# A change to a kernel

A Trainium2 kernel in raw Bass. Each change is traced through the code before it is run; then its result is given, and at the end why.

## The inputs

From the reference program:

~~~python
kernel_name = 'mk_adaln_d1_jaxref_r4_2e6611'
~~~

The reference program's inputs, by name, type and shape:

~~~text
L0_attn_x: float32 [16, 512, 256]
L0_attn_qkv_w: float32 [768, 256]
L0_attn_qkv_b: float32 [768]
L0_attn_proj_w: float32 [256, 256]
L0_attn_proj_b: float32 [256]
L0_ffn_gate_kernel: float32 [256, 16]
L0_ffn_gate_bias: float32 [16]
L0_ffn_w_gate: float32 [16, 256, 128]
L0_ffn_w_up: float32 [16, 256, 128]
L0_ffn_w_down: float32 [16, 128, 256]
L0_ffn_sw_gate: float32 [256, 256]
L0_ffn_sw_up: float32 [256, 256]
L0_ffn_sw_down: float32 [256, 256]
L0_c: float32 [16, 256]
L0_wmod: float32 [256, 1536]
~~~

## The kernel

This version passes the check below. Parts that the changes do not touch are left out, as marked.

~~~python
from contextlib import ExitStack
import numpy as np
import concourse.bass as bass
from concourse import mybir
F32 = mybir.dt.float32
F32R = mybir.dt.float32r
BF16 = mybir.dt.bfloat16
ALU = mybir.AluOpType
ACT = mybir.ActivationFunctionType
AX = mybir.AxisListType
P = 128
NB, N, C = 16, 512, 256
H, HD = 16, 16
HALF = HD // 2
E, M = 16, 128
SLOTS = E + 2
TT = N // P
CT = C // P
Q4 = H // 4
LN_EPS = 1e-5
TOPK_EPS = 1e-20
ROUTE_SCALE = 2.5
GATE_MIN = 0.25
SM_SCALE = float(HD) ** -0.5
CONST_DMAS = 11
SENTINEL = -3.0e38
Q_PART = (0, 0, 1, 1, 0, 2)
K_PART = (0, 1, 0, 1, 2, 0)
GROUPS = len(Q_PART)
ROWS = GROUPS * HD
SHIFT_ROWS = 2
SA, CA, GA, GPB, SB, CB, GB = range(0, 14, 2)
MODS = 14
PAIRS = H * TT // 2
RING = PAIRS + 2
TILES = H * TT
GRP = TILES // 4
LN_STEPS = 3 * TT + 1
ROPE_STEPS = 12
PART_STEPS = 8
NORM_STEPS = 4
RT_STEPS = 32
STACK_DMAS = 2 * 2 * GROUPS
SHARED = SLOTS - E
MAX_SLOTS = range(1, 8)
EXP_GROUPS = {8: 4, 9: 3, 10: 3, 11: 3, 12: 3}
FOLDED = 2
FOLD_SLOTS = MAX_SLOTS[:-1]
ROWS_SLOT = MAX_SLOTS[-1] + 1
FOLD_STEPS = 5
LOAD_X = 3
LN1_STATS, LN1_ROWS, LN1_TURN, LN1_SPLIT = 9, 10, 11, 12
TAIL = 13
VW = HD + 1
def build(nc, x, cT, wmod, wqkv, qkb, vb, pw, pb, gk, gb, wffn, cosT, sinT, ident_in, tri_in, out):
    ctx = ExitStack()
    with ctx:
        def sb(name, shape, dt=F32):
            return ctx.enter_context(nc.sbuf_tensor(name, shape, dt))
        def sem(name):
            return ctx.enter_context(nc.semaphore(name))
# ... lines 62 to 67 left out
        pw_s = sb("pw_s", [P, Q4, C])
# ... lines 69 to 86 left out
        on = sb("on", [P, Q4, N])
# ... lines 88 to 91 left out
        hf = sb("hf", [P, CT, N])
        h_hi = sb("h_hi", [P, CT, N], F32R)
        h_lo = sb("h_lo", [P, CT, N], F32R)
# ... lines 95 to 106 left out
        cd = nc.dram_tensor("combine_rows", [E, N], F32, kind="Internal").ap()
        S4 = ctx.enter_context(nc.psum_tensor("S4", [P, 4, N], F32))
        S = [S4[:, i, :] for i in range(4)]
        G = ctx.enter_context(nc.psum_tensor("G", [P, N], F32))
        U = ctx.enter_context(nc.psum_tensor("U", [P, N], F32))
        Y = [ctx.enter_context(nc.psum_tensor(f"Y{i}", [P, N], F32)) for i in range(2)]
        O = S[3]
# ... lines 114 to 128 left out
        def cut(*shape):
            n = int(np.prod(shape))
            v = scratch[:, at[0]:at[0] + n]
            at[0] += n
            names = "abc"[:len(shape)]
            return v.rearrange(f"p ({' '.join(names)}) -> p {' '.join(names)}",
                               **dict(zip(names[1:], shape[1:]))) if len(shape) > 1 else v
# ... lines 136 to 148 left out
        def upper(ap):
            return ap.bitcast(BF16)[:, 1::2]
# ... lines 151 to 159 left out
        s_xres = sem("s_xres")
        s_ln1, s_ln2 = sem("s_ln1"), sem("s_ln2")
        s_rstd1, s_rstd2 = sem("s_rstd1"), sem("s_rstd2")
        s_ht1, s_ht2 = sem("s_ht1"), sem("s_ht2")
        s_he1, s_he2 = sem("s_he1"), sem("s_he2")
        s_hs1 = sem("s_hs1")
        s_hh2, s_hs2 = sem("s_hh2"), sem("s_hs2")
        s_qk = sem("s_qk")
        s_v = sem("s_v")
        s_vb = sem("s_vb")
        s_rope = sem("s_rope")
        s_pa = sem("s_pa")
        s_pp = sem("s_pp")
# ... lines 173 to 182 left out
        s_nm = sem("s_nm")
        s_pj = sem("s_pj")
        s_ae = sem("s_ae")
# ... lines 186 to 201 left out
        s_ye = sem("s_ye")
# ... lines 203 to 206 left out
        def later(b):
            return not isinstance(b, int) or b > 0
# ... lines 209 to 233 left out
        def maxima_of(e):
            own = [item for item in ring_of[e] if item not in folded.get(e, [])]
            return own[0:2] + [("fold", e - 1)] * (e - 1 in folded) + own[2:]
# ... lines 237 to 251 left out
        def _(sp):
            def load_cb(f, x):
                if x < 3:
                    last = max(k for k in range(E) if k % 3 == x)
                    if later(f):
                        sp.wait_ge(s_fp, 2 * SLOTS * (f - 1) + 2 * (SHARED + last) + 1)
                else:
                    sp.wait_ge(s_fp, 2 * SLOTS * f + 2 * (SHARED + x - 3) + 1)
                sp.dma_start(cb[:, x % 3, :], cd[x, :].partition_broadcast(P)).then_inc(s_cb[x % 3], 16)
            def shift_rows(b, half):
                sp.wait_ge(s_rd, ring_dve * b + nth[ring_at[("rows", half)]])
                for part in range(SHIFT_ROWS):
                    dst = qs[ROWS + part:ROWS + part + 1, half * 8:half * 8 + 8, :] \
                        .rearrange("o h n -> o (h n)").rearrange("o (r q) -> o r q", q=P)
                    sp.dma_start(dst, mT[:, half, part, :]).then_inc(s_mrow[half], 16)
            def stack(n, t):
                for r in range(2):
                    sp.wait_ge(s_pp, PART_STEPS * n + 4 * t + 3 + r)
                    for g in range(GROUPS):
                        row = g * HD + r * HALF
                        dst = (qs, ks)[t][row:row + HALF, :, :]
                        src = parts[t][:, (Q_PART, K_PART)[t][g], r, :]
                        sp.dma_start(dst, src).then_inc(s_stk, 16)
            def load_x_ln(b, first):
                if first:
                    sp.wait_ge(s_ht1, 2)
                else:
                    sp.wait_ge(s_x2, 16 * b)
                    sp.nop(nofuse=True)
                sp.dma_start(xa[:, :, :], x_t[b + 1]).then_inc(s_xln, 16)
            def load_x_res(b, last):
                if last:
                    sp.wait_ge(s_x2, 16 * b)
                    sp.nop(nofuse=True)
                else:
                    sp.wait_ge(s_ht1, 2 * b + 4)
                    sp.nop(nofuse=True)
                sp.dma_start(xa[:, :, :], x_t[b]).then_inc(s_xres, 16)
            def store(f):
                sp.wait_ge(s_ya, 2 * f + 4)
                sp.nop(nofuse=True)
                sp.dma_start(out_t[f], x2[:, :, :]).then_inc(s_out, 16)
            def keep_residual(b, first):
                if first:
                    sp.wait_ge(s_wlo, 2 * SLOTS)
                else:
                    sp.wait_ge(s_out, 16 * b)
                    sp.nop(nofuse=True)
                sp.wait_ge(s_rs, 2 * b + 2)
                sp.dma_start(x2[:, :, :], xa[:, :, :]).then_inc(s_x2, 16)
            def combine_rows(b):
                sp.wait_ge(s_ce, b + 1)
                sp.nop(nofuse=True)
                for i in range(3):
                    if later(b):
                        sp.wait_ge(s_cb[i], 16 * cb_uses[i] * b)
                        sp.nop(nofuse=True)
                sp.dma_start(cd, nrm[0:E, :]).then_inc(s_cdw, 16)
                sp.wait_ge(s_cdw, 16 * b + 16)
                sp.nop(nofuse=True)
                for x in range(3):
                    load_cb(b, x)
            def iteration(b, first=False, last=False):
                f = b - 1
                for e in range(0 if first else 1, SLOTS):
# ... lines 317 to 324 left out
                    elif 3 <= e + 1 < E:
                        load_cb(f, e + 1)
                    if e == LOAD_X and not last:
                        load_x_ln(b, first)
                    if e == LN1_TURN:
                        load_x_res(b, last)
                    if e == TAIL and not last:
                        stack(b + 1, 0)
                    if e == TAIL + 2 and not last:
                        stack(b + 1, 1)
                combine_rows(b)
                if not first:
                    store(f)
                keep_residual(b, first)
            sp.dma_start(xa[:, :, :], x_t[0]).then_inc(s_xln, 16)
# ... lines 340 to 360 left out
        def _(pool):
            def combine(f, e):
                pool.wait_ge(s_fd, 2 * SLOTS * f + 2 * e + 1)
                if e < SHARED:
                    pool.nop(nofuse=True)
                    pool.tensor_scalar(ff[:, e % 2, :], ff[:, e % 2, :], 0.5, None,
                                       ALU.mult).then_inc(s_fp, 1)
                else:
                    x = e - SHARED
                    pool.wait_ge(s_cb[x % 3], 16 * cb_uses[x % 3] * f + 16 * (x // 3 + 1))
                    pool.tensor_tensor(ff[:, e % 2, :], ff[:, e % 2, :], cb[:, x % 3, :],
                                       ALU.mult).then_inc(s_fp, 1)
            def in_low(f, e):
                pool.wait_ge(s_ih, SLOTS * f + e + 1)
                if e or later(f):
                    pool.wait_ge(s_dn, SLOTS * f + e)
                pool.tensor_tensor(in_lo[:, :], ff[:, e % 2, :], in_hi[:, :].bitcast(F32),
                                   ALU.subtract).then_inc(s_fp, 1)
            def remainders(n, t, which):
                for r in range(2):
                    k = PART_STEPS * n + 4 * t + 2 * which + r
                    pool.wait_ge(s_pa, k + 1)
                    dst = rope_a[r] if which == 0 else parts[t][:, 2, r, :]
                    pool.tensor_tensor(dst, rope_a[r], parts[t][:, which, r, :], ALU.subtract).then_inc(s_pp, 1)
            def rstd(n, s_ln, ve, r, s_r):
                pool.wait_ge(s_ln, LN_STEPS * n + 2 * TT + 1)
                pool.tensor_tensor(r[:, :], ve[:, :], mhalf[:, :], ALU.pow).then_inc(s_r, 1)
            def h_low(b):
                for c in range(CT):
                    pool.wait_ge(s_hh2, 2 * b + c + 1)
                    pool.tensor_tensor(h_lo[:, c, :], hf[:, c, :], h_hi[:, c, :].bitcast(F32),
                                       ALU.subtract).then_inc(s_hs2, 1)
            def weights_lo(e):
                pool.wait_ge(s_whi, 2 * e + 1)
                st = stage[e % 2]
                pool.tensor_tensor(wgu_lo[:, e, :, :, :].rearrange("p a c m -> p (a c m)"), st[:, 0:512],
                                   wgu_hi[:, e, :, :, :].rearrange("p a c m -> p (a c m)").bitcast(F32),
                                   ALU.subtract).then_inc(s_wlo, 1)
                pool.wait_ge(s_whi, 2 * e + 2)
                pool.tensor_tensor(wd_lo[:, e, :], st[:, 512:768],
                                   wd_hi[:, e, :].bitcast(F32), ALU.subtract).then_inc(s_wlo, 1)
            def iteration(b, first=False, last=False):
                f = b - 1
                for e in range(0 if first else 1, SLOTS):
                    if first:
                        weights_lo(e)
                    if e == SLOTS - 1:
                        h_low(b)
                    if not first:
                        combine(f, e)
                    if not last:
                        if e == LN1_ROWS:
                            rstd(b + 1, s_ln1, ve1, rstd1, s_rstd1)
                        if e == TAIL:
                            remainders(b + 1, 0, 0)
                        if e == TAIL + 2:
                            remainders(b + 1, 1, 1)
                    if not first:
                        in_low(f, e)
                    if not last:
                        if e == TAIL:
                            remainders(b + 1, 0, 1)
                        if e == TAIL + 1:
                            remainders(b + 1, 1, 0)
                    if e == TAIL + 1:
                        rstd(b, s_ln2, ve2, rstd2, s_rstd2)
                combine(b, 0)
                in_low(b, 0)
            pool.wait_ge(s_pre, 1)
            rstd(0, s_ln1, ve1, rstd1, s_rstd1)
            for t in range(2):
                remainders(0, t, 0)
                remainders(0, t, 1)
            iteration(0, first=True)
            with pool.Fori(1, NB - 1) as b:
                iteration(b)
            iteration(NB - 1, last=True)
# ... lines 438 to 441 left out
        def _(act):
            def mod(b, k):
                return modB[:, bass.ds(b * MODS + k, 1)]
            def gate_tanh(f, e):
                act.wait_ge(s_g, SLOTS * f + e + 1)
                if e >= 2 or later(f):
                    act.wait_ge(s_fp, 2 * SLOTS * f + 2 * e - 2)
                act.activation(ff[:, e % 2, :], G[:, :], ACT.Tanh, scale=0.5).then_inc(s_th, 1)
            def in_high(f, e):
                act.wait_ge(s_fd, 2 * SLOTS * f + 2 * e + 2)
                if e or later(f):
                    act.wait_ge(s_dn, SLOTS * f + e)
                act.activation(in_hi[:, :], ff[:, e % 2, :], ACT.Copy).then_inc(s_ih, 1)
            def copy_pair(b, e, j):
                slot = FOLD_SLOTS.index(e)
                i = ring_at[folded[e][j]]
                act.wait_ge(s_smx, RING * b + i + 1)
                if slot >= 2:
                    act.wait_ge(s_fo, steps_of_folds * b + FOLD_STEPS * (slot - 2) + 1)
                lo = 2 if i % 2 == 0 else 0
                act.activation(tiles_b[slot % 2][:, 2 * j:2 * j + 2, :], S4[:, lo:lo + 2, :],
                               ACT.Copy).then_inc(s_ra, 1)
            def exp_group(b, g):
                for j in range(4):
                    s = 4 * g + j
                    act.wait_ge(s_st, TILES * b + s + 1)
                    if j == 0 and g >= 2:
                        act.wait_ge(s_pv, GRP * b + g - 1)
                    act.activation(pt[:, g % 2, j, :], S[s % 3], ACT.Exp, scale=SM_SCALE).then_inc(s_ex, 1)
            def h_evac(n, banks, s_ht, s_he, scale, bias):
                for c in range(CT):
                    act.wait_ge(s_ht, 2 * n + 2)
                    act.activation(hf[:, c, :], banks[c], ACT.Identity, scale=mod(n, scale + c),
                                   bias=mod(n, bias + c)).then_inc(s_he, 1)
            def part_copies(n, t, which):
                for r in range(2):
                    if which == 0:
                        act.wait_ge(s_rope, ROPE_STEPS * n + 6 * t + 3 * (r + 1))
                    else:
                        act.wait_ge(s_pp, PART_STEPS * n + 4 * t + r + 1)
                    act.activation(parts[t][:, which, r, :], rope_a[r], ACT.Copy).then_inc(s_pa, 1)
            def proj_evac(b):
                for c in range(CT):
                    act.wait_ge(s_pj, 2 * b + c + 1)
                    act.activation(hf[:, c, :], S[2 + c], ACT.Identity, scale=mod(b, GA + c),
                                   bias=mod(b, GPB + c)).then_inc(s_ae, 1)
            def logits_copy(b):
                act.wait_ge(s_lg, 2 * b + 1)
                act.copy(nrm[0:E, :], S[2][0:E, :]).then_inc(s_la, 1)
            def router_tanh(b):
                act.wait_ge(s_lg, 2 * b + 2)
                if later(b):
                    act.wait_ge(s_rt, RT_STEPS * b)
                act.activation(rv[:, :, :].rearrange("p t e -> p (t e)"), S[3][:, 0:TT * E], ACT.Tanh,
                               scale=0.5).then_inc(s_la, 1)
            def combine_copy(f):
                act.wait_ge(s_ct, f + 1)
                act.copy(nrm[0:E, :], S[0][0:E, :]).then_inc(s_ce, 1)
            def y_evac(f):
                act.wait_ge(s_dn, SLOTS * (f + 1))
                for c in range(CT):
                    act.activation(hf[:, c, :], Y[c][:, :], ACT.Copy, scale=mod(f, GB + c)).then_inc(s_ye, 1)
            def h_high(b, first):
                act.wait_ge(s_he2, 2 * b + 2)
                if not first:
                    act.wait_ge(s_u, SLOTS * b)
                for c in range(CT):
                    act.activation(h_hi[:, c, :], hf[:, c, :], ACT.Copy).then_inc(s_hh2, 1)
            def weights_hi(e):
                act.wait_ge(s_stage[e % 2], 16 * (e // 2 + 1))
                st = stage[e % 2]
                act.activation(wgu_hi[:, e, :, :, :].rearrange("p a c m -> p (a c m)"), st[:, 0:512],
                               ACT.Copy).then_inc(s_whi, 1)
                act.activation(wd_hi[:, e, :], st[:, 512:768], ACT.Copy).then_inc(s_whi, 1)
            def iteration(b, first=False, last=False):
                f = b - 1
                for e in range(0 if first else 1, SLOTS):
# ... lines 519 to 528 left out
                    for j in range(len(folded.get(e, []))):
                        copy_pair(b, e, j)
                    for g in gs[1:3] if e == LN1_TURN else gs[0:3]:
                        exp_group(b, g)
                    if e == TAIL and not last:
                        part_copies(b + 1, 0, 0)
                    if e == TAIL + 2 and not last:
                        part_copies(b + 1, 1, 1)
                    if e == TAIL + 2:
                        h_evac(b, S[2:4], s_ht2, s_he2, CB, SB)
                    if e == SLOTS - 1:
                        h_high(b, first)
                    if not first:
                        in_high(f, e)
                    if e == TAIL + 3:
                        logits_copy(b)
                    for g in gs[3:]:
                        exp_group(b, g)
                    if e == TAIL:
                        if not last:
                            part_copies(b + 1, 0, 1)
                        proj_evac(b)
                    if e == TAIL + 1 and not last:
                        part_copies(b + 1, 1, 0)
                    if e == TAIL + 3:
                        router_tanh(b)
                if not first:
                    y_evac(f)
                gate_tanh(b, 0)
                combine_copy(b)
                in_high(b, 0)
            act.wait_ge(s_const, 16 * CONST_DMAS)
            act.activation(c_tanh, c_raw, ACT.Tanh, scale=0.5).then_inc(s_cact, 1)
            act.wait_ge(s_pre, PRE_STEPS)
            h_evac(0, S[0:2], s_ht1, s_he1, CA, SA)
            for t in range(2):
                part_copies(0, t, 0)
                part_copies(0, t, 1)
            iteration(0, first=True)
            with act.Fori(1, NB - 1) as b:
                iteration(b)
            iteration(NB - 1, last=True)
            for e in range(1, SLOTS):
                gate_tanh(NB - 1, e)
                in_high(NB - 1, e)
            y_evac(NB - 1)
        @block.tensor
        def _(pe):
            def split_mm(out_ap, w_hi, w_lo, x_hi, x_lo, first, last):
                pe.matmul(out_ap, w_hi, x_hi, start=first, stop=False)
                pe.matmul(out_ap, w_hi, x_lo, start=False, stop=False)
                return pe.matmul(out_ap, w_lo, upper(x_hi), start=False, stop=last)
            def gate(f, e, turned=False):
                if e == 0:
                    pe.wait_ge(s_hs2, 2 * f + 2)
                if e or later(f):
                    pe.wait_ge(s_fd, 2 * SLOTS * f + 2 * e - 1)
                if e == LN1_TURN and turned:
                    pe.wait_ge(s_he1, 2 * f + 6)
                for c in range(CT):
                    mm = split_mm(G[:, :], wgu_hi[:, e, 0, c, :], wgu_lo[:, e, 0, c, :],
                                  h_hi[:, c, :], h_lo[:, c, :], c == 0, c == CT - 1)
                mm.then_inc(s_g, 1)
            def up(f, e):
                if e or later(f):
                    pe.wait_ge(s_fd, 2 * SLOTS * f + 2 * e)
                for c in range(CT):
                    mm = split_mm(U[:, :], wgu_hi[:, e, 1, c, :], wgu_lo[:, e, 1, c, :],
                                  h_hi[:, c, :], h_lo[:, c, :], c == 0, c == CT - 1)
                mm.then_inc(s_u, 1)
            def down(f, e, halves=range(CT)):
                for c in halves:
                    if c == 0:
                        pe.wait_ge(s_ih, SLOTS * f + e + 1)
                        pe.wait_ge(s_fp, 2 * SLOTS * f + 2 * e + 2)
                    mm = split_mm(Y[c][:, :], wd_hi[:, e, c * P:(c + 1) * P], wd_lo[:, e, c * P:(c + 1) * P],
                                  in_hi[:, :], in_lo[:, :], e == 0, e == SLOTS - 1)
                    if c == CT - 1:
                        mm.then_inc(s_dn, 1)
            def max_item(b, item):
                kind, k = item
# ... lines 610 to 623 left out
                if kind == "pair":
                    for j in range(2):
                        h, q = divmod(2 * k + j, TT)
                        mm = pe.matmul(banks[j], qs[0:ROWS, h, q * P:(q + 1) * P], ks[0:ROWS, h, :],
                                       start=True, stop=True)
                    mm.then_inc(s_smx, 1)
                else:
                    pe.wait_ge(s_mm, 4 * b + 2 * k + 2)
                    for part in range(2):
                        mm = pe.transpose(S[3].bitcast(BF16)[0:32, part * P:(part + 1) * P],
                                          m12[:, k, part, :], ident_b[:, :])
                    mm.then_inc(s_smx, 1)
            def scores_times_v(b, g):
                quad, kt = divmod(g, TT)
                if g == 0:
                    pe.wait_ge(s_mrow[0], 32 * b + 32)
                    pe.wait_ge(s_rd, ring_dve * (b + 1) - 2)
                if quad == 2 and kt == 0:
                    pe.wait_ge(s_mrow[1], 32 * b + 32)
                for j in range(4):
                    s, h = 4 * g + j, 4 * quad + j
                    if s >= 3:
                        pe.wait_ge(s_ex, TILES * b + s - 2)
                    elif s == 2:
                        pe.wait_ge(s_rd, ring_dve * (b + 1) - 1)
                    pe.matmul(S[s % 3], ks[0:ROWS + SHIFT_ROWS, h, kt * P:(kt + 1) * P],
                              qs[0:ROWS + SHIFT_ROWS, h, :], start=True, stop=True).then_inc(s_st, 1)
                    if g and j % 2:
                        times_v(b, g - 1, range(j - 1, j + 1))
            def times_v(b, g, heads=range(4)):
                quad, kt = divmod(g, TT)
                if g == 0 and 0 in heads:
                    pe.wait_ge(s_rd, ring_dve * (b + 1))
                if kt == 0 and quad and 0 in heads:
                    pe.wait_ge(s_nm, NORM_STEPS * Q4 * b + NORM_STEPS * (quad - 1) + 1)
                for j in heads:
                    h = 4 * quad + j
                    pe.wait_ge(s_ex, TILES * b + 4 * g + j + 1)
                    mm = pe.matmul(O[32 * j:32 * j + 32, :], v_s[:, kt, h * VW:h * VW + 32], pt[:, g % 2, j, :],
                                   start=(kt == 0), stop=(kt == TT - 1))
                if 3 in heads:
                    mm.then_inc(s_pv, 1)
            def h_transposes(src, banks, s_ht):
                for c in range(CT):
                    for t in range(TT):
                        mm = pe.transpose(banks[c][:, t * P:(t + 1) * P], src[:, t, c * P:(c + 1) * P], ident[:, :])
                    mm.then_inc(s_ht, 1)
            def qk(n, t):
                if t == 0:
                    pe.wait_ge(s_hs1, 4 * n + 4)
                else:
                    pe.wait_ge(s_rope, ROPE_STEPS * n + 6)
                for r in range(2):
                    col = (2 * t + r) * P
                    for c in range(CT):
                        mm = split_mm(S[r], wqkv_hi[:, c, col:col + P], wqkv_lo[:, c, col:col + P],
                                      h1_hi[:, c, :], h1_lo[:, c, :], c == 0, c == CT - 1)
                    mm.then_inc(s_qk, 1)
            def v_proj(n):
                pe.wait_ge(s_rope, ROPE_STEPS * n + 12)
                for t in range(TT):
                    o = S[t // 2][:, (t % 2) * C:(t % 2 + 1) * C]
                    tok = slice(t * P, (t + 1) * P)
                    for c in range(CT):
                        pe.matmul(o, h1_hi[:, c, tok], wqkv_hi[:, c, 2 * C:], start=(c == 0), stop=False)
                        pe.matmul(o, h1_lo[:, c, tok], wqkv_hi[:, c, 2 * C:], start=False, stop=False)
                        mm = pe.matmul(o, upper(h1_hi[:, c, tok]), wqkv_lo[:, c, 2 * C:],
                                       start=False, stop=(c == CT - 1))
                    if t % 2:
                        mm.then_inc(s_v, 1)
            def projection(b):
                pe.wait_ge(s_nm, NORM_STEPS * Q4 * (b + 1))
                for c in range(CT):
                    for quad in range(Q4):
                        mm = pe.matmul(S[2 + c], pw_s[:, quad, c * P:(c + 1) * P], on[:, quad, :],
                                       start=(quad == 0), stop=(quad == Q4 - 1))
                    mm.then_inc(s_pj, 1)
            def back_transposes(src, banks, s_t):
                for t in range(TT):
                    for c in range(CT):
                        o = (t % 2) * C + c * P
                        mm = pe.transpose(banks[t // 2][:, o:o + P], src[:, c, t * P:(t + 1) * P], ident[:, :])
                    if t % 2:
                        mm.then_inc(s_t, 1)
            def logits(b):
                pe.wait_ge(s_he2, 2 * b + 2)
                for c in range(CT):
                    mm = pe.matmul(S[2][0:E, :], gk_s[:, c, :], hf[:, c, :], start=(c == 0), stop=(c == CT - 1))
                mm.then_inc(s_lg, 1)
            def logit_transposes(b):
                pe.wait_ge(s_la, 2 * b + 1)
                pe.nop(nofuse=True)
                for t in range(TT):
                    mm = pe.transpose(S[3][:, t * E:(t + 1) * E], nrm[0:E, t * P:(t + 1) * P], ident[0:E, 0:E])
                mm.then_inc(s_lg, 1)
            def combine_transposes(f):
                pe.wait_ge(s_rt, RT_STEPS * (f + 1))
                for t in range(TT):
                    mm = pe.transpose(S[0][0:E, t * P:(t + 1) * P], comb[:, t, :], ident[:, :])
                mm.then_inc(s_ct, 1)
            def iteration(b, first=False, last=False):
                f = b - 1
                for e in range(0 if first else 1, SLOTS):
# ... lines 727 to 740 left out
                    for item in items[0:1]:
                        max_item(b, item)
                    if e == TAIL:
                        times_v(b, GRP - 1)
                        if not last:
                            qk(b + 1, 0)
                    if e == TAIL + 1 and not last:
                        qk(b + 1, 1)
                    if not first:
                        up(f, e)
                    if e == TAIL + 2 and not last:
                        v_proj(b + 1)
                    for item in items[1:2]:
                        max_item(b, item)
                    for g in gs[1:2]:
                        scores_times_v(b, g)
                    if not first:
                        down(f, e - 1, range(CT)[0:1])
                    if e == TAIL + 3:
                        logits(b)
                    for item in items[2:3]:
# ... lines 762 to 765 left out
                        down(f, e - 1, range(CT)[1:])
                    for item in items[3:]:
                        max_item(b, item)
                    for g in gs[3:]:
                        scores_times_v(b, g)
                    if e == TAIL:
                        projection(b)
                    if e == TAIL + 1:
                        pe.wait_ge(s_ae, 2 * b + 2)
                        back_transposes(hf, S[2:4], s_at)
                    if e == TAIL + 2:
                        pe.wait_ge(s_ln2, LN_STEPS * (b + 1))
                        h_transposes(hft, S[2:4], s_ht2)
                    if e == TAIL + 3:
                        logit_transposes(b)
                if not first:
# ... lines 782 to 789 left out
            def y_back(f, combines):
                pe.wait_ge(s_ce, combines)
                pe.wait_ge(s_ye, 2 * f + 2)
                back_transposes(hf, S[0:2], s_yt)
            pe.wait_ge(s_wmod, 16)
            pe.wait_ge(s_pre, SILU_STEPS)
            for k in range(6 * CT):
                for c in range(CT):
                    mm = pe.matmul(S[2][:, k * NB:(k + 1) * NB], wmod_v[:, c, k * P:(k + 1) * P],
                                   c_silu[:, c * NB:(c + 1) * NB], start=(c == 0), stop=(c == CT - 1))
            mm.then_inc(s_modp, 1)
            pe.wait_ge(s_ln1, LN_STEPS)
            h_transposes(xa, S[0:2], s_ht1)
# ... lines 803 to 818 left out
        def _(dve):
            def gated(f, e):
                dve.wait_ge(s_th, SLOTS * f + e + 1)
                dve.scalar_tensor_tensor(ff[:, e % 2, :], ff[:, e % 2, :], 1.0, G[:, :], ALU.add,
                                         ALU.mult).then_inc(s_fd, 1)
            def times_up(f, e):
                dve.wait_ge(s_u, SLOTS * f + e + 1)
                dve.wait_ge(s_fp, 2 * SLOTS * f + 2 * e + 1)
                dve.tensor_tensor(ff[:, e % 2, :], ff[:, e % 2, :], U[:, :], ALU.mult).then_inc(s_fd, 1)
# ... lines 828 to 863 left out
            def split_maxima(b, half):
                m = mx[:, 32 * half:32 * half + 32]
                dve.tensor_copy(m12[:, half, 0, :], m).then_inc(s_mm, 1)
                dve.wait_ge(s_mm, 4 * b + 2 * half + 1)
                dve.tensor_tensor(m12[:, half, 1, :], m, m12[:, half, 0, :], ALU.subtract).then_inc(s_mm, 1)
            def norm(b, quad):
                k = NORM_STEPS * Q4 * b + NORM_STEPS * quad
                dve.wait_ge(s_pv, GRP * b + 4 * quad + 4)
                if quad:
                    dve.wait_ge(s_nm, k)
                elif later(b):
                    dve.wait_ge(s_cdw, 16 * b)
                else:
                    dve.wait_ge(s_rope, ROPE_STEPS)
                dve.transpose(nrm[:, :], O).then_inc(s_nm, 1)
                by_token = nrm[:, :].rearrange("p (k d) -> p k d", d=32)
                dve.wait_ge(s_nm, k + 1)
                dve.reciprocal(rec[:, :], by_token[:, :, HD]).then_inc(s_nm, 1)
                dve.wait_ge(s_nm, k + 2)
                dve.tensor_tensor(by_token, by_token, rec[:, :].unsqueeze(2).broadcast_to([P, N // 32, 32]),
                                  ALU.mult).then_inc(s_nm, 1)
                dve.wait_ge(s_nm, k + 3)
                dve.transpose(on[:, quad, :], nrm[:, :]).then_inc(s_nm, 1)
            def ln_stats(n, st, mv, ve, s_ln):
                for t in range(TT):
                    dve.bn_stats(st[:, t, :], xa[:, t, :]).then_inc(s_ln, 1)
                for t in range(TT):
                    dve.wait_ge(s_ln, LN_STEPS * n + TT)
                    dve.nop(nofuse=True)
                    dve.bn_aggr(mv[:, t, :], st[:, t, :]).then_inc(s_ln, 1)
                dve.wait_ge(s_ln, LN_STEPS * n + 2 * TT)
                dve.tensor_scalar(ve[:, :], mv[:, :, 1], LN_EPS, None, ALU.add).then_inc(s_ln, 1)
            def ln_rows(n, dst, mv, r, s_ln, s_r):
                dve.wait_ge(s_r, n + 1)
                for t in range(TT):
                    dve.tensor_scalar(dst[:, t, :], xa[:, t, :], mv[:, t, 0:1], r[:, t:t + 1],
                                      ALU.subtract, ALU.mult).then_inc(s_ln, 1)
            def split_h1(n):
                for c in range(CT):
                    dve.wait_ge(s_he1, 2 * n + c + 1)
                    dve.tensor_copy(h1_hi[:, c, :], hf[:, c, :]).then_inc(s_hs1, 1)
                for c in range(CT):
                    dve.wait_ge(s_hs1, 4 * n + c + 1)
                    dve.tensor_tensor(h1_lo[:, c, :], hf[:, c, :], h1_hi[:, c, :].bitcast(F32),
                                      ALU.subtract).then_inc(s_hs1, 1)
            def rope(n, t):
                b0, b1 = qkb_s[:, 2 * t:2 * t + 1], qkb_s[:, 2 * t + 1:2 * t + 2]
                k = 6 * t
                for r in range(2):
                    c0, c1, op = ((cos_s, sin_s, ALU.subtract), (sin_s, cos_s, ALU.add))[r]
                    dve.wait_ge(s_qk, 4 * n + 2 * t + 1)
                    if t:
                        dve.wait_ge(s_pp, PART_STEPS * n + 3 + r)
                    dve.scalar_tensor_tensor(rope_a[r], S[0], b0, c0[:, :], ALU.add,
                                             ALU.mult).then_inc(s_rope, 1)
                    dve.wait_ge(s_qk, 4 * n + 2 * t + 2)
                    if k:
                        dve.wait_ge(s_rope, ROPE_STEPS * n + k)
                    elif later(n):
                        dve.wait_ge(s_nm, NORM_STEPS * Q4 * n)
                    dve.scalar_tensor_tensor(rope_b, S[1], b1, c1[:, :], ALU.add,
                                             ALU.mult).then_inc(s_rope, 1)
                    dve.wait_ge(s_rope, ROPE_STEPS * n + k + 2)
                    dve.tensor_tensor(rope_a[r], rope_a[r], rope_b, op).then_inc(s_rope, 1)
                    k += 3
            def v_bias(n):
                for t in range(TT):
                    dve.wait_ge(s_v, 2 * n + t // 2 + 1)
                    dve.tensor_tensor(v_heads[t][:, :, 0:HD],
                                      S[t // 2][:, (t % 2) * C:(t % 2 + 1) * C].rearrange("p (h d) -> p h d", h=H),
                                      vb_s[:, :].rearrange("p (h d) -> p h d", h=H), ALU.add).then_inc(s_vb, 1)
            def add_y(f):
                x2f = x2[:, :, :].rearrange("p t c -> p (t c)")
                dve.wait_ge(s_x2, 16 * f + 16)
                for i in range(2):
                    dve.wait_ge(s_yt, 2 * f + i + 1)
                    dve.tensor_tensor(x2f[:, i * N:(i + 1) * N], S[i], x2f[:, i * N:(i + 1) * N],
                                      ALU.add).then_inc(s_ya, 1)
            def residual(b):
                xaf = xa[:, :, :].rearrange("p t c -> p (t c)")
                dve.wait_ge(s_xres, 16 * b + 16)
                for i in range(2):
                    dve.wait_ge(s_at, 2 * b + i + 1)
                    dve.tensor_tensor(xaf[:, i * N:(i + 1) * N], S[2 + i], xaf[:, i * N:(i + 1) * N],
                                      ALU.add).then_inc(s_rs, 1)
            top, mid, low, gs, rank = (rs_[:, i, :] for i in range(5))
            done = [0]
            def count(ins):
                ins.then_inc(s_rt, 1)
                done[0] += 1
            def router_step(b, ins):
                count(ins)
                dve.wait_ge(s_rt, RT_STEPS * b + done[0])
            def group_scores(b):
                done[0] = 0
                def step(ins):
                    router_step(b, ins)
                count(dve.memset(rw[:, :, E:E + 4], SENTINEL))
                dve.wait_ge(s_la, 2 * b + 2)
                step(dve.tensor_scalar(rv[:, :, :], rv[:, :, :], 0.5, 0.5, ALU.mult, ALU.add))
                step(dve.tensor_tensor(rv[:, :, :], rv[:, :, :],
                                       gb_s[:, :].unsqueeze(1).broadcast_to([P, TT, E]), ALU.add))
                v4 = rv[:, :, :].rearrange("p t (g k) -> p (t g) k", k=4)
                p2, q2 = rp, rq
                count(dve.tensor_tensor(p2, v4[:, :, 0:2], v4[:, :, 2:4], ALU.max))
                step(dve.tensor_tensor(q2, v4[:, :, 0:2], v4[:, :, 2:4], ALU.min))
                count(dve.tensor_tensor(top, p2[:, :, 0], p2[:, :, 1], ALU.max))
                count(dve.tensor_tensor(mid, p2[:, :, 0], p2[:, :, 1], ALU.min))
                step(dve.tensor_tensor(low, q2[:, :, 0], q2[:, :, 1], ALU.max))
                step(dve.tensor_tensor(mid, mid, low, ALU.max))
                step(dve.tensor_tensor(gs, top, mid, ALU.add))
            def group_ranks(b):
                def step(ins):
                    router_step(b, ins)
# ... lines 978 to 994 left out
            def pick_experts(b):
                def step(ins):
                    router_step(b, ins)
                dve.wait_ge(s_rt, RT_STEPS * b + done[0])
                dve.nop(nofuse=True)
                for t in range(TT):
                    count(dve.max(r8[:, t, :], rw[:, t, 0:E]))
                dve.wait_ge(s_rt, RT_STEPS * b + done[0])
                step(dve.memset(r8[:, :, 4:8], SENTINEL))
                dve.nop(nofuse=True)
                for t in range(TT):
                    count(dve.match_replace(rr[:, t, :], r8[:, t, :], rw[:, t, :], -SENTINEL))
                dve.wait_ge(s_rt, RT_STEPS * b + done[0])
                step(dve.tensor_tensor(rsel[:, :, :], rr[:, :, 0:E], rw[:, :, 0:E], ALU.not_equal))
                step(dve.tensor_tensor(rsel[:, :, :], rsel[:, :, :], rw[:, :, 0:E], ALU.mult))
                step(dve.tensor_reduce(rsum[:, 0, :], rsel[:, :, :], AX.X, ALU.add))
                step(dve.tensor_scalar(rsum[:, 1, :], rsum[:, 0, :], TOPK_EPS, None, ALU.add))
                step(dve.reciprocal(rsum[:, 2, :], rsum[:, 1, :]))
                step(dve.scalar_tensor_tensor(comb[:, :, :], rsel[:, :, :], 0.5 * ROUTE_SCALE,
                                              rsum[:, 2, :].unsqueeze(2).broadcast_to([P, TT, E]),
                                              ALU.mult, ALU.mult))
                assert done[0] == RT_STEPS, done
            def iteration(b, first=False, last=False):
                f = b - 1
                for e in range(0 if first else 1, SLOTS):
# ... lines 1020 to 1040 left out
                    if not first:
                        times_up(f, e)
                    if e == TAIL + 2 and not last:
                        v_bias(b + 1)
                    for item in work[1:]:
                        max_item(b, item)
                    for quad in late:
                        norm(b, quad)
                    if not last:
                        if e == LN1_STATS:
                            dve.wait_ge(s_xln, 16 * b + 32)
                            ln_stats(b + 1, st1, mv1, ve1, s_ln1)
                        if e == LN1_ROWS:
                            ln_rows(b + 1, xa, mv1, rstd1, s_ln1, s_rstd1)
                    if e == TAIL + 1:
                        if not last:
                            rope(b + 1, 1)
                        residual(b)
                        dve.wait_ge(s_rs, 2 * b + 2)
                        ln_stats(b, st2, mv2, ve2, s_ln2)
                    if e == TAIL + 3:
                        group_scores(b)
                pick_experts(b)
                gated(b, 0)
                times_up(b, 0)
                if first:
                    dve.nop(nofuse=True).then_inc(s_ya, 2)
                else:
                    add_y(f)
            pre = [0]
            def step(ins):
                ins.then_inc(s_pre, 1)
                pre[0] += 1
                dve.wait_ge(s_pre, pre[0])
# ... lines 1075 to 1119 left out
SILU_STEPS = 7
PRE_STEPS = SILU_STEPS + 2 + 6 + 10 + 1
# ... lines 1122 to 1129 left out
    def cols(w):
        return w.reshape(C, 2, M).transpose(1, 0, 2)
# ... lines 1132 to 1145 left out
def kernel(**inputs):
    import concourse.bacc as bacc
    from concourse.bass_utils import run_bass_kernel_spmd
    nc = bacc.Bacc("TRN2", target_bir_lowering=False, num_devices=1)
    arrays = {k: np.ascontiguousarray(v) for k, v in layouts({k: np.asarray(v) for k, v in inputs.items()}).items()}
    args = {k: nc.dram_tensor(k, v.shape, F32, kind="ExternalInput").ap() for k, v in arrays.items()}
    out = nc.dram_tensor("out", (NB, N, C), F32, kind="ExternalOutput").ap()
    build(nc, **args, out=out)
    r = run_bass_kernel_spmd(nc, [arrays], core_ids=[0])
    return r.results[0]["out"]
~~~

## The check

Each version is built for the chip and then run in the instruction-level simulator with its race detector on. The run must end, and the outputs must be finite and agree with the reference within bounds. A version can fail by a data race, a semaphore race, a deadlock, NaN or inf, wrong values, a read of memory that it has not written, or a refusal by the build. The simulator fills memory that was never written with NaN and refuses most reads of bytes that still belong to an earlier tile.

## Change 1, to the kernel above

~~~diff
--- before.py
+++ after.py
@@ -163,7 +163,8 @@
         s_ht1, s_ht2 = sem("s_ht1"), sem("s_ht2")
         s_he1, s_he2 = sem("s_he1"), sem("s_he2")
         s_hs1 = sem("s_hs1")
-        s_hh2, s_hs2 = sem("s_hh2"), sem("s_hs2")
+        s_hh2 = sem("s_hh2")
+        s_hs2 = [sem("s_hs2p"), sem("s_hs2v")]
         s_qk = sem("s_qk")
         s_v = sem("s_v")
         s_vb = sem("s_vb")
@@ -330,7 +331,7 @@
                         load_x_res(b, last)
                     if e == TAIL and not last:
                         stack(b + 1, 0)
-                    if e == TAIL + 2 and not last:
+                    if e == TAIL + 1 and not last:
                         stack(b + 1, 1)
                 combine_rows(b)
                 if not first:
@@ -386,10 +387,9 @@
                 pool.wait_ge(s_ln, LN_STEPS * n + 2 * TT + 1)
                 pool.tensor_tensor(r[:, :], ve[:, :], mhalf[:, :], ALU.pow).then_inc(s_r, 1)
             def h_low(b):
-                for c in range(CT):
-                    pool.wait_ge(s_hh2, 2 * b + c + 1)
-                    pool.tensor_tensor(h_lo[:, c, :], hf[:, c, :], h_hi[:, c, :].bitcast(F32),
-                                       ALU.subtract).then_inc(s_hs2, 1)
+                pool.wait_ge(s_hh2, 2 * b + 1)
+                pool.tensor_tensor(h_lo[:, 0, :], hf[:, 0, :], h_hi[:, 0, :].bitcast(F32),
+                                   ALU.subtract).then_inc(s_hs2[0], 1)
             def weights_lo(e):
                 pool.wait_ge(s_whi, 2 * e + 1)
                 st = stage[e % 2]
@@ -404,23 +404,22 @@
                 for e in range(0 if first else 1, SLOTS):
                     if first:
                         weights_lo(e)
+                    if not first:
+                        combine(f, e)
                     if e == SLOTS - 1:
                         h_low(b)
-                    if not first:
-                        combine(f, e)
                     if not last:
                         if e == LN1_ROWS:
                             rstd(b + 1, s_ln1, ve1, rstd1, s_rstd1)
                         if e == TAIL:
                             remainders(b + 1, 0, 0)
-                        if e == TAIL + 2:
+                        if e == TAIL + 1:
                             remainders(b + 1, 1, 1)
                     if not first:
                         in_low(f, e)
                     if not last:
                         if e == TAIL:
                             remainders(b + 1, 0, 1)
-                        if e == TAIL + 1:
                             remainders(b + 1, 1, 0)
                     if e == TAIL + 1:
                         rstd(b, s_ln2, ve2, rstd2, s_rstd2)
@@ -480,11 +479,10 @@
                     else:
                         act.wait_ge(s_pp, PART_STEPS * n + 4 * t + r + 1)
                     act.activation(parts[t][:, which, r, :], rope_a[r], ACT.Copy).then_inc(s_pa, 1)
-            def proj_evac(b):
-                for c in range(CT):
-                    act.wait_ge(s_pj, 2 * b + c + 1)
-                    act.activation(hf[:, c, :], S[2 + c], ACT.Identity, scale=mod(b, GA + c),
-                                   bias=mod(b, GPB + c)).then_inc(s_ae, 1)
+            def proj_evac(b, c):
+                act.wait_ge(s_pj, 2 * b + c + 1)
+                act.activation(hf[:, c, :], S[2 + c], ACT.Identity, scale=mod(b, GA + c),
+                               bias=mod(b, GPB + c)).then_inc(s_ae, 1)
             def logits_copy(b):
                 act.wait_ge(s_lg, 2 * b + 1)
                 act.copy(nrm[0:E, :], S[2][0:E, :]).then_inc(s_la, 1)
@@ -532,10 +530,8 @@
                         exp_group(b, g)
                     if e == TAIL and not last:
                         part_copies(b + 1, 0, 0)
-                    if e == TAIL + 2 and not last:
+                    if e == TAIL + 1 and not last:
                         part_copies(b + 1, 1, 1)
-                    if e == TAIL + 2:
-                        h_evac(b, S[2:4], s_ht2, s_he2, CB, SB)
                     if e == SLOTS - 1:
                         h_high(b, first)
                     if not first:
@@ -547,9 +543,12 @@
                     if e == TAIL:
                         if not last:
                             part_copies(b + 1, 0, 1)
-                        proj_evac(b)
-                    if e == TAIL + 1 and not last:
-                        part_copies(b + 1, 1, 0)
+                        proj_evac(b, 0)
+                        if not last:
+                            part_copies(b + 1, 1, 0)
+                        proj_evac(b, 1)
+                    if e == TAIL + 2:
+                        h_evac(b, S[2:4], s_ht2, s_he2, CB, SB)
                     if e == TAIL + 3:
                         router_tanh(b)
                 if not first:
@@ -580,7 +579,8 @@
                 return pe.matmul(out_ap, w_lo, upper(x_hi), start=False, stop=last)
             def gate(f, e, turned=False):
                 if e == 0:
-                    pe.wait_ge(s_hs2, 2 * f + 2)
+                    pe.wait_ge(s_hs2[0], f + 1)
+                    pe.wait_ge(s_hs2[1], f + 1)
                 if e or later(f):
                     pe.wait_ge(s_fd, 2 * SLOTS * f + 2 * e - 1)
                 if e == LN1_TURN and turned:
@@ -691,13 +691,13 @@
                                        start=False, stop=(c == CT - 1))
                     if t % 2:
                         mm.then_inc(s_v, 1)
-            def projection(b):
-                pe.wait_ge(s_nm, NORM_STEPS * Q4 * (b + 1))
-                for c in range(CT):
-                    for quad in range(Q4):
-                        mm = pe.matmul(S[2 + c], pw_s[:, quad, c * P:(c + 1) * P], on[:, quad, :],
-                                       start=(quad == 0), stop=(quad == Q4 - 1))
-                    mm.then_inc(s_pj, 1)
+            def projection(b, c):
+                if c == 0:
+                    pe.wait_ge(s_nm, NORM_STEPS * Q4 * (b + 1))
+                for quad in range(Q4):
+                    mm = pe.matmul(S[2 + c], pw_s[:, quad, c * P:(c + 1) * P], on[:, quad, :],
+                                   start=(quad == 0), stop=(quad == Q4 - 1))
+                mm.then_inc(s_pj, 1)
             def back_transposes(src, banks, s_t):
                 for t in range(TT):
                     for c in range(CT):
@@ -744,8 +744,6 @@
                         times_v(b, GRP - 1)
                         if not last:
                             qk(b + 1, 0)
-                    if e == TAIL + 1 and not last:
-                        qk(b + 1, 1)
                     if not first:
                         up(f, e)
                     if e == TAIL + 2 and not last:
@@ -769,7 +767,10 @@
                     for g in gs[3:]:
                         scores_times_v(b, g)
                     if e == TAIL:
-                        projection(b)
+                        projection(b, 0)
+                        if not last:
+                            qk(b + 1, 1)
+                        projection(b, 1)
                     if e == TAIL + 1:
                         pe.wait_ge(s_ae, 2 * b + 2)
                         back_transposes(hf, S[2:4], s_at)
@@ -906,6 +907,10 @@
                     dve.wait_ge(s_hs1, 4 * n + c + 1)
                     dve.tensor_tensor(h1_lo[:, c, :], hf[:, c, :], h1_hi[:, c, :].bitcast(F32),
                                       ALU.subtract).then_inc(s_hs1, 1)
+            def h_low(b):
+                dve.wait_ge(s_hh2, 2 * b + 2)
+                dve.tensor_tensor(h_lo[:, 1, :], hf[:, 1, :], h_hi[:, 1, :].bitcast(F32),
+                                  ALU.subtract).then_inc(s_hs2[1], 1)
             def rope(n, t):
                 b0, b1 = qkb_s[:, 2 * t:2 * t + 1], qkb_s[:, 2 * t + 1:2 * t + 2]
                 k = 6 * t
@@ -1052,14 +1057,15 @@
                             ln_stats(b + 1, st1, mv1, ve1, s_ln1)
                         if e == LN1_ROWS:
                             ln_rows(b + 1, xa, mv1, rstd1, s_ln1, s_rstd1)
+                    if e == TAIL and not last:
+                        rope(b + 1, 1)
                     if e == TAIL + 1:
-                        if not last:
-                            rope(b + 1, 1)
                         residual(b)
                         dve.wait_ge(s_rs, 2 * b + 2)
                         ln_stats(b, st2, mv2, ve2, s_ln2)
                     if e == TAIL + 3:
                         group_scores(b)
+                h_low(b)
                 pick_experts(b)
                 gated(b, 0)
                 times_up(b, 0)
~~~

### Trace

1. The hunks, in order.
- `s_hs2` becomes two semaphores, `s_hs2p` and `s_hs2v`.
- SP: `stack(b + 1, 1)` moves from slot 15 to slot 14 (TAIL = 13).
- Pool `h_low` keeps only column block 0 of `h_lo`, `hf` and `h_hi`, and increments `s_hs2[0]`.
- Pool iteration: `combine` precedes `h_low`; `remainders(b+1,1,0)` moves to slot 13 and `remainders(b+1,1,1)` to slot 14.
- ACT: `proj_evac` takes `c`; `part_copies(b+1,1,0)` sits between its two halves in slot 13; `part_copies(b+1,1,1)` moves to slot 14; `h_evac` moves behind `in_high` in slot 15.
- PE: `gate` waits on both `s_hs2`; `projection` takes `c`; `qk(b+1,1)` sits between its halves in slot 13, on S[0] and S[1].
- DVE: a new `h_low` handles block 1; `rope(b+1,1)` moves to the end of slot 13; `h_low(b)` comes after the loop, before `pick_experts`.

2. Semaphore counts. Pool increments `s_hs2[0]` once per b and DVE increments `s_hs2[1]` once per b. `gate(f, 0)` waits for `f + 1` on each: 1 for b=0, 8 for b=7, 16 for b=15. Each semaphore has a single producer in program order, so the thresholds are exact. `s_pj` and `s_ae` still receive two increments per b, block 0 first.

3. Does the slot-13 chain close in a cycle? Take b=0, n=1.
- PE runs `qk(1,0)`, then `projection(0,0)` after `s_nm >= 16`, then `qk(1,1)` after `s_rope >= 12+6 = 18`, then `projection(0,1)`.
- DVE `rope(1,1)` needs `s_qk >= 4+2+1 = 7`, and `s_pp >= 8+3 = 11` for r=0 and 12 for r=1. Those values come from Pool `remainders(1,0,1)`.
- That needs ACT `part_copies(1,0,1)`, which waits `s_pp >= 9` and 10 from `remainders(1,0,0)`. None of this needs `rope(1,1)`.
- ACT `proj_evac(0,0)` waits `s_pj >= 1`, which precedes `qk(1,1)` on PE. `part_copies(1,1,0)` waits `s_rope >= 12+6+3 = 21`, then 24. Pool `remainders(1,1,0)` waits `s_pa >= 13`, 14.
- `proj_evac(0,1)` waits `s_pj >= 2`, and `projection(0,1)` waits for nothing from ACT.
The printed chain advances. The position of `rope(b+1,0)` is in omitted iteration lines.

4. Slot 14. ACT `part_copies(n,1,1)` waits `s_pp >= 8n+5`, 6, given by `remainders(n,1,0)` in slot 13. Pool `remainders(n,1,1)` waits `s_pa >= 8n+7`, 8, given by that ACT call. SP `stack(n,1)` waits `s_pp >= 8n+7`, 8. On Pool, `combine(f,14)` is issued first, so `times_up(f,14)` has its input. For b=14, n=15 the numbers shift only by constants; for b=15, `not last` removes all of these. No cycle appears.

5. Are S[0] to S[3] safe in the new order? `qk(n,1)` overwrites S[0] and S[1] only after `s_rope >= 12n+6`, when `rope(n,0)` has read both. `v_proj` waits `12n+12`. `projection(b,0)` writes S[2] and `projection(b,1)` writes S[3]; both follow `s_nm >= 16(b+1)`, which includes the DVE transpose reading O. ACT reads S[2] or S[3] only after the matching `s_pj`, while PE works in other banks. `back_transposes` waits `s_ae >= 2b+2`. No bank conflict in these lines.

6. `rope_a` and `parts`. Second use of `rope_a[r]` waits `s_pp >= 8n+3+r`, the last Pool read-write for that r. `stack(n,1)` writes `qs`/`ks` earlier than before, but its `s_pp` follows `s_pa`, `s_rope`, `s_qk`, and PE issued `qk` after `times_v(b, GRP-1)`; MATMULs complete in program order. The reads of `qs`/`ks` of b are therefore complete.

7. `h_evac` moved behind `in_high(f,15)`. It waits `s_ht2 >= 2b+2` from the end of PE's slot 15. `back_transposes` has by then read `hf`, being earlier on PE. `logits` waits `s_he2 >= 2b+2`. Nothing in slot 15 of PE waits for `s_he2`, so the move closes with `pe.wait_ge(s_he2, 2 * b + 2)` in slot 16.

8. Does each `h_lo` write wait for its old readers? `h_high` waits `s_u >= SLOTS*b`, so every `up(f, .)`, and every gate before it on PE, has finished. DVE waits `s_hh2 >= 2b+2`, behind that. RAW on `hf[:,1,:]` and `h_hi[:,1,:]` is also closed by it. The operands are SBUF fp32 views starting at partition 0, legal for DVE; the output dtype F32R was already accepted for a subtract on Pool.

9. Who overwrites `hf` after `h_low`? For b >= 1, `y_evac(f)` runs on ACT after the loop: `act.wait_ge(s_dn, SLOTS * (f + 1))`, then `act.activation(hf[:, c, :], Y[c][:, :], ...)`. At b=1, f=0 this is `s_dn >= 18`, after `down(0,17)`.
- Before the change `down(0,17)` waited `s_fp >= 36`, the increment of `in_low(0,17)`, issued on Pool after both subtracts of `h_low(1)`. That ordered both reads of `hf` before `y_evac`.
- Now Pool carries only block 0 through that chain. The block 1 read is `dve.tensor_tensor(h_lo[:, 1, :], hf[:, 1, :], ...)`, issued after the loop.
- `down(0,17)` needs `s_ih >= 18` and `s_fp >= 36`. The first needs `s_fd >= 36`, from `times_up(0,17)`, which stands before `h_low(1)` on DVE. The second comes from Pool. Neither contains `s_hs2[1]` or any DVE increment later than `times_up(0,17)`.
So ACT can write `hf[:,1,:]` with nothing proving that DVE has read it.

10. Could another wait close it? `s_hs2[1]` is waited only in `gate(b,0)` on PE. `combine_transposes(b)` waits `s_rt`, also later on DVE. If either stood ahead of `down(f,17)` on PE, `s_dn` would carry the order. The after-loop lines of PE's iteration are omitted; what is printed is that they begin with an `if not first:` branch, whereas `gate(b,0)` is needed in the first iteration too. ACT's own order is `y_evac(f)`, then `gate_tanh(b,0)`, then `combine_copy(b)`, which fits a PE order with the last `down` first. ACT itself waits on nothing else between `h_high` and `y_evac` from DVE except `times_up(f,17)`. On the printed lines the pair stays unordered.

11. Do the DVE neighbours of `h_low` deadlock? `s_hh2` needs `s_u >= 18b`, which needs `s_fd >= 36f+34`, from `times_up(f,16)`. All precede `h_low`. Pool `combine(f,17)` before its `h_low` only frees `times_up(f,17)` sooner. No hang.

12. Weighing. Counts, banks, `rope_a` and liveness closed. The open place is the write of `hf[:,1,:]` by `y_evac(f)` against the DVE read in `h_low(b)`, first met at b=1. In time the read probably comes first, so values would hold, but a race detector looks for an ordering edge, and only unprinted PE placement could supply one. The forecast is a data race on `hf`, with the omitted placement as the main doubt.

Verdict before the run: it fails with a data race (chance of passing: 36 in 100).

### Result

The version failed with a data race.

~~~text
RaceCondition: Single-core race (core 0)
WRITE(hf) without proper synchronization with prior op READ(hf) which is DVE instruction #386, but this WRITE is only synchronized with DVE instructions through #385.
Prior Instruction I-6670 : DVE TensorTensor wait:S[s_hh2]>=R[DVE_tmp_6543] out=[dt.float32r@h_lo_set+512:[[1024, 128], [1, 512]]] in=[dt.float32@hf_set+512:[[1024, 128], [1, 512]], dt.float32@h_hi_set+512:[[1024, 128], [1, 512]]] op=AluOpType.subtract  update:S[s_hs2v]++1
Current Instruction I-2073 : ACT Activation out=[dt.float32@hf_set+512:[[1024, 128], [1, 512]]] in=[dt.float32@Y1_set:[[512, 128], [1, 512]], 0, dt.float32@modB_set:R[Activation_tmp_2071][[224, 128], [1, 1]], 0] func=ActivationFunctionType.Copy  update:S[s_ye]++1
~~~

## Trying a fix

Step 9 found this fault. The message's READ is I-6670, DVE #386, block 1 of `h_low`, which updates `s_hs2v`; its WRITE is I-2073, ACT's `Y1` copy in `y_evac`, updating `s_ye` and ordered only behind DVE #385.

~~~diff
--- before.py
+++ after.py
@@ -553,4 +553,5 @@
                         router_tanh(b)
                 if not first:
+                    act.wait_ge(s_hs2[1], b + 1)
                     y_evac(f)
                 gate_tanh(b, 0)
~~~

The count `b + 1` is exactly the increment of DVE `h_low(b)`, so both hf writes follow its read. DVE needs only `s_hh2` from `h_high(b)`, earlier on ACT, so no printed cycle arises. The wait stays out of the final `y_evac(NB - 1)`, where 17 would never come. Pool's block 0 remains ordered through `s_dn`. The main doubt is a second race from the moved slot-13 and slot-14 work, hidden by this one. Chance of passing: 84 in 100.

The patched version passed the check.

The run confirms that waiting for `s_hs2[1]` at `b + 1` closes the race and that no hidden fault shows in the simulator; the patched version was not run on a chip. It cures the fault and orders a little more than it must: the block 0 copy now waits for DVE too, where a wait between the two copies of `y_evac` would do. "DVE needs only `s_hh2`" holds for `h_low`'s own wait; ahead of it stand waits such as `s_la` in `group_scores(b)`.

## Why change 1 failed

The deciding rule is the message's and the code's: a write needs a wait that covers another engine's earlier read of the same bytes. Before the change both subtracts stood on Pool ahead of `in_low(f,17)`, so the count that `down(f,17)` awaited covered them. The Trainium skill's architecture page says engines run independently and unsynchronised access to one memory is a real hazard. On a chip the read can start once `times_up` is issued and ACT's two `h_high` copies are done (`s_hh2`), while the write still awaits ACT's `in_high(f,17)` and PE's `down(f,17)`, so the read would likely come first (not run), but nothing guarantees it.

The trace in hindsight. Step 9 decided it, and its numbers recount correctly.

Step 6 is false in two places. "`stack(n,1)` writes `qs`/`ks` earlier": `(qs, ks)[t]` with t=1 is `ks` only. "the last Pool read-write for that r": `remainders(n,0,1)` only reads `rope_a[r]` and writes `parts`.

Step 10 inferred the PE order after the loop from left-out lines. The message settles that no wait supplies the edge. Steps 3 and 7 also leaned on unprinted iteration lines; the patched version, which keeps that order and passed, settles their hang doubts.

To carry over. When part of a reader moves to another engine, check each later overwriter of its source: a wait that covered the read through the old engine's queue order may no longer cover it.
